# A change to a kernel

A Trainium2 kernel in raw Bass. Each change is traced through the code before it is run; then its result is given, and at the end why.

## The inputs

From the reference program:

~~~python
kernel_name = 'mk_macaron_d1_jaxref_r8_b701f2'
~~~

The reference program's inputs, by name, type and shape:

~~~text
L0_attn_x: float32 [16, 256, 128]
L0_attn_Wq: float32 [128, 512]
L0_attn_Wkv: float32 [128, 128]
L0_attn_Wo: float32 [512, 128]
L0_attn_norm_w: float32 [128]
L0_attn_norm_b: float32 [128]
L0_attn_out_norm_w: float32 [128]
L0_attn_out_norm_b: float32 [128]
L0_ffn_norm1_w: float32 [128]
L0_ffn_norm2_w: float32 [128]
L0_ffn_Wq: float32 [128, 128]
L0_ffn_Wdkv: float32 [64, 128]
L0_ffn_Wuk: float32 [128, 64]
L0_ffn_Wuv: float32 [128, 64]
L0_ffn_Wo: float32 [128, 128]
L0_ffn_ln_g: float32 [64]
L0_ffn_ln_b: float32 [64]
L0_ffn_gate_w: float32 [4, 128]
L0_ffn_gate_b: float32 [4]
L0_ffn_W1: float32 [4, 512, 128]
L0_ffn_b1: float32 [4, 512]
L0_ffn_W2: float32 [4, 128, 512]
L0_ffn_b2: float32 [4, 128]
~~~

## The kernel

This version passes the check below. Parts that the changes do not touch are left out, as marked.

~~~python
from contextlib import ExitStack
import concourse.bass as bass
import numpy as np
from concourse import mybir
F32 = mybir.dt.float32
F32R = mybir.dt.float32r
BF16 = mybir.dt.bfloat16
I32 = mybir.dt.int32
U32 = mybir.dt.uint32
ALU = mybir.AluOpType
ACT = mybir.ActivationFunctionType
AX = mybir.AxisListType
P = 128
NB, SEQ, D = 16, 256, 128
NT = NB * SEQ // P
KT = SEQ // P
MH, MD = 16, 8
HH = MH // 2
LAT = 64
NE, HID = 4, 512
HC = HID // P
AH, AD = 8, 64
PAIRS = AH // 2
# ... lines 24 to 28 left out
ASCALE = float(AD) ** -0.5
def is_int(v):
    return isinstance(v, int)
def due(count):
    return max(count, 0) if is_int(count) else count
def value(eng, count):
    return due(count) if is_int(count) else eng.to_reg(count)
def cols(start, size):
    return slice(start, start + size) if is_int(start) else bass.ds(start, size)
def words(view):
# ... lines 39 to 45 stand in the diff
    pass
X_FIRST = 1
CT = 4
CN = CT * P
CHUNKS = (NB * SEQ + NE * (CN - 1)) // CN
REGION = NB * SEQ
ROW_XN, ROW_U, ROW_X, ROW_ID, ROW_W = 0, D, 2 * D, 3 * D, 3 * D + 8
ROW_BUFS, W_BUFS = 4, 3
# ... lines 54 to 64 left out
def load_inputs(sp, T, A, L):
    tokens = A["x"].rearrange("b (k p) d -> p (b k) d", p=P)
    X = T.X[:, :].rearrange("p (t d) -> p t d", d=D)
    cut = X_FIRST * KT
    sp.dma_start(X[:, 0:cut, :], tokens[:, 0:cut, :]).then_inc(L.first, 16)
    sp.dma_start(T.latent_weights[:, :], A["latent_weights"]).then_inc(L.first, 16)
    sp.dma_start(T.latent_rows[:, :], A["latent_rows"]).then_inc(L.first, 16)
    sp.dma_start(X[:, cut:NT, :], tokens[:, cut:NT, :]).then_inc(L.x, 16)
    sp.dma_start(T.weights[:, :], A["weights"]).then_inc(L.rest, 16)
    sp.dma_start(T.spread[:, :], A["spread"].to_broadcast([P, SPREAD_W])).then_inc(L.rest, 16)
def make_constants(pool, T, L):
# ... lines 76 to 99 left out
    pool.affine_select(out=T.neg[:, :, :], in_=T.neg[:, :, :], compare_op=ALU.is_ge, fill=-BIG, base=0,
                       pattern=[[0, 4], [-1, P]], channel_multiplier=1).then_inc(T.made, 1)
def make_buffers(pool, T, L):
    for buf in range(VA_BUFS):
# ... lines 104 to 106 left out
    for buf in range(VA_BUFS):
        blocks = T.va[buf][:, :].rearrange("p (a c x) -> p a c x", c=3, x=VW)
        ins = pool.memset(blocks[:, :, 0:3:2, MD:MD + 1], 1.0)
# ... lines 110 to 120 left out
SLOTS = len(UNITS)
# ... lines 122 to 124 left out
TURN_ORDER = [turn for s in range(SLOTS) for turn in TURNS[s]]
MISC_BANKS = 3
BANK = {"out_t": 0, "max_t": 1, "wo": 2, "un_t": 0, "gate": 1, "latent": 2, "q": 0, "rank": 1, "latent_t": 2, "v": 0,
        "k": 1, "head_t": 2, "gate_t": 0}
SCORE_SLOTS = {0: (-1, 4), 1: (-1, 5), 2: (0, 0), 3: (0, 1), 4: (0, 2), 5: (0, 3)}
# ... lines 130 to 142 left out
def before(kind, b):
    bank = BANK[kind]
    line = [(k, i + off) for i in range(FIRST_STEP, LAST_STEP) for k, off in TURN_ORDER
            if BANK[k] == bank and 0 <= i + off < NB]
    at = line.index((kind, b))
    return line[at - 1] if at else None
# ... lines 149 to 156 left out
        self.turn = {k: sem(f"mla_{k}_ready") for k, _ in TURN_ORDER}
        self.taken = {k: sem(f"mla_{k}_taken") for k, _ in TURN_ORDER}
# ... lines 159 to 173 left out
        self.exp = [sem(f"mla_exp{v}") for v in range(2)]
        self.masked = [sem(f"mla_masked{g}") for g in range(2)]
        self.ov_full = [sem(f"mla_ov_full{g}") for g in range(2)]
# ... lines 177 to 182 left out
        self.xn = sem("mla_xn")
# ... lines 184 to 186 left out
        self.sorted = [sem(f"mla_sorted{n}") for n in range(2)]
def mla_phase(nc, T, S, base, L=None, A=None):
    tiles = ExitStack()
    with tiles:
        def sb(name, shape, dt=F32):
            return tiles.enter_context(nc.sbuf_tensor(f"mla{base}_{name}", shape, dt))
        def pb(name):
            return tiles.enter_context(nc.psum_tensor(f"mla{base}_{name}", [P, 512], F32))
# ... lines 195 to 212 left out
        mx = [sb(f"mx{n}", [P, KT, MH]) for n in range(2)]
        mt_hi = sb("mt_hi", [MH, SEQ], F32R)
        mt_lo = sb("mt_lo", [MH, SEQ], F32R)
        pr = sb("pr", [P, SLOTS * 2, 512])
        ot = sb("ot", [P, 2, SEQ])
        rec = sb("rec", [P, KT * MH])
# ... lines 219 to 221 left out
        rows = [sb(f"rows{n}", [P, KT, ROW_W]) for n in range(2)]
# ... lines 223 to 240 left out
        ov = pb("ov")
        banks = [pb(f"misc{n}") for n in range(MISC_BANKS)]
        misc = {kind: banks[BANK[kind]] for kind, _ in TURN_ORDER}
        block = tiles.enter_context(nc.Block(f"mla{base}"))
        X = T.X
        def queries(buf, half, used, h, first, size):
            at = h * 2 * SEQ + first
            return T.stack[buf][half * HALF:half * HALF + used, at:at + size]
        def keys(buf, half, used, h, first, size):
            at = (h * 2 + 1) * SEQ + first
# ... lines 251 to 256 left out
        def ok(b):
            return 0 <= b < NB
        def n(b):
            return max(b + base + 1, 0)
# ... lines 261 to 268 left out
        def _(sp):
# ... lines 270 to 403 left out
            def exponentials(b, v):
                for half in range(2):
                    act.wait_ge(S.st_full[half], nu(b, v))
                    act.wait_ge(S.ov_full[v // 3], n(b - 1))
                    act.activation(pr[:, 2 * v + half, :], st[half][:, :], ACT.Exp, scale=MSCALE)\
                        .then_inc(S.exp[half], 1)
# ... lines 410 to 498 left out
            def row_stats(b):
                if L and b == 0:
                    dve.wait_ge(L.first, 3 * 16)
                if L and b == X_FIRST:
                    dve.wait_ge(L.x, 16)
                for k in range(KT):
                    ins = dve.bn_stats(st6[:, k, :], X[:, cols(b * SEQ + k * D, D)])
                ins.then_inc(S.bn, 1)
                dve.wait_ge(S.bn, n(b))
                dve.wait_ge(S.rnorm, n(b - 1))
                for k in range(KT):
                    ins = dve.bn_aggr(mv[:, k, :], st6[:, k, :])
                ins.then_inc(S.stats, 1)
# ... lines 512 to 572 left out
                dve.tensor_tensor(lg[:, :, :], misc["gate"][:, 0:KT * NE].rearrange("p (k e) -> p k e", e=NE),
                                  T.gate_b[:, :].unsqueeze(1).to_broadcast([P, KT, NE]), ALU.add)\
# ... lines 575 to 634 left out
        def _(pe):
# ... lines 636 to 747 left out
            def value_products(b, g):
                if g == 0:
                    pe.wait_ge(S.taken["v"], n(b))
                    pe.wait_ge(S.ov_taken[1], n(b - 1))
                else:
                    pe.wait_ge(S.ov_taken[0], n(b))
                pe.wait_ge(S.masked[g], n(b))
                for kt in range(KT):
                    for half in range(2):
                        for m in range(4):
                            v = 3 * g + (m // 2 if kt == 0 else 2)
                            size = SEQ - kt * P
                            at = (m % 2 if kt == 0 else m) * size
                            block_at = ((kt * HH + 4 * g + m) * 3 + half) * VW
                            ins = pe.matmul(ov[2 * VW * m:2 * VW * (m + 1), kt * P:SEQ],
                                            va[b % VA_BUFS][:, block_at:block_at + 2 * VW],
                                            pr[:, 2 * v + half, at:at + size], start=(kt == 0 and half == 0),
                                            stop=(kt == KT - 1 and half == 1), skip_group_check=True)
                ins.then_inc(S.ov_full[g], 1)
# ... lines 767 to 769 left out
            for i in steps:
                for s in range(SLOTS):
# ... lines 772 to 779 left out
                    off, v = SCORE_SLOTS[s]
# ... lines 781 to 787 left out
        self.rows = [sem(f"moe_rows{n}") for n in range(ROW_BUFS)]
        self.xt_ready = [sem(f"moe_xt_ready{n}") for n in range(2)]
        self.xt = sem("moe_xt")
# ... lines 791 to 797 left out
def moe_phase(nc, T, S, phase, dst):
    tiles = ExitStack()
    with tiles:
        def sb(name, shape, dt=F32):
            return tiles.enter_context(nc.sbuf_tensor(f"moe{phase}_{name}", shape, dt))
        def pb(name):
            return tiles.enter_context(nc.psum_tensor(f"moe{phase}_{name}", [P, 512], F32))
# ... lines 805 to 814 left out
        before = sb("before", [P, CHUNKS])
# ... lines 816 to 823 left out
        rows = [sb(f"rows{n}", [P, CT, ROW_W]) for n in range(ROW_BUFS)]
        xT = [sb(f"xT{n}", [D, CN]) for n in range(2)]
# ... lines 826 to 833 left out
        def n(c):
            return phase * CHUNKS + c + 1
# ... lines 836 to 840 left out
        def _(sp):
# ... lines 842 to 854 left out
        def _(pool):
# ... lines 856 to 867 left out
        def _(act):
            def take_input(c):
                act.wait_ge(S.xt_ready[c % 2], uses(c, 2))
                if c >= 2:
                    act.wait_ge(S.h_full[HC - 1], n(c - 2))
                act.activation(xT[c % 2][:, :], xp[c % 2][:, :], ACT.Copy, scale=T.norm2[:, 0:1]).then_inc(S.xt, 1)
# ... lines 874 to 885 left out
        def _(dve):
# ... lines 887 to 931 left out
            def finish(c):
# ... lines 933 to 939 left out
                dve.tensor_tensor(ys[:, :, :], yb[:, :, :], inputs[:, :, ROW_U:ROW_U + D], ALU.add).then_inc(S.summed, 1)
# ... lines 941 to 943 left out
                dve.scalar_tensor_tensor(o[buf][:, :, :], ys[:, :, :], 0.5, inputs[:, :, ROW_X:ROW_X + D],
                                         op0=ALU.mult, op1=ALU.add).then_inc(S.out, 1)
# ... lines 946 to 953 left out
        def _(pe):
            def turn_input(c):
                buf = c % 2
                pe.wait_ge(S.rows[c % ROW_BUFS], uses(c, ROW_BUFS) * 16)
                if c >= 2:
                    pe.wait_ge(S.xt, n(c - 2))
                for k in range(CT):
                    ins = pe.transpose(xp[buf][:, k * P:(k + 1) * P], rows[c % ROW_BUFS][:, k, ROW_XN:ROW_XN + D], T.ident[:, :])
                ins.then_inc(S.xt_ready[buf], 1)
            def block_in(c, q):
                buf = c % 2
                if q == 0:
                    pe.wait_ge(S.w[c % W_BUFS], uses(c, W_BUFS) * 16)
                    pe.wait_ge(S.xt, n(c))
# ... lines 968 to 981 left out
            for c in range(CHUNKS):
# ... lines 983 to 988 left out
                if c + 1 < CHUNKS:
                    turn_input(c + 1)
# ... lines 991 to 1003 stand in the diff
        self.stats = sem("mqa_stats")
        self.sum_eps = sem("mqa_sum_eps")
        self.load = [sem(f"mqa_load{part}") for part in range(LOADS)]
        self.veps = sem("mqa_veps")
        self.rnorm = sem("mqa_rnorm")
        self.xn = sem("mqa_xn")
        self.turn = {k: sem(f"mqa_{k}_ready") for k, _ in MISC_ORDER}
        self.taken = {k: sem(f"mqa_{k}_taken") for k, _ in MISC_ORDER}
        self.k_hi = sem("mqa_k_hi")
        self.vals = sem("mqa_vals")
# ... lines 1014 to 1028 stand in the diff
        self.o_rnorm = sem("mqa_o_rnorm")
# ... lines 1030 to 1036 stand in the diff
        def sb(name, shape, dt=F32):
            return tiles.enter_context(nc.sbuf_tensor(f"mqa_{name}", shape, dt))
        def pb(name):
            return tiles.enter_context(nc.psum_tensor(f"mqa_{name}", [P, 512], F32))
        st6 = sb("st6", [P, KT, 6])
        mv = sb("mv", [P, KT, 2])
# ... lines 1043 to 1054 stand in the diff
        pr = sb("pr", [P, PR4, KT, SEQ])
        pt = sb("pt", [P, PR4, KT, SEQ])
        oT = sb("oT", [P, PAIRS, SEQ])
        o_sb = sb("o_sb", [P, KT, D])
        ost6 = sb("ost6", [P, KT, 6])
        omv = sb("omv", [P, KT, 2])
        oveps = sb("oveps", [P, KT])
        ors = sb("ors", [P, KT])
# ... lines 1063 to 1072 stand in the diff
        def ok(b):
# ... lines 1074 to 1094 stand in the diff
                iteration(i, i % 2)
            pairs = (NB - 2 - first) // 2
            with eng.Fori(0, pairs) as j:
                iteration(j * 2 + first, 1)
# ... lines 1099 to 1116 stand in the diff
        def _(pool):
# ... lines 1118 to 1124 stand in the diff
                    .then_inc(S.sum_eps, 1)
                pool.wait_ge(S.sum_eps, due(n(b)))
                pool.tensor_tensor(veps[:, 1, :], veps[:, 0, :], mv[:, :, 1], ALU.add).then_inc(S.veps, 1)
                pool.wait_ge(S.veps, due(n(b)))
# ... lines 1129 to 1139 stand in the diff
                pool.tensor_tensor(o_w[:, :, :], o_n[:, :, :], row(T.out_w), ALU.mult).then_inc(S.o_w, 1)
                pool.wait_ge(S.o_w, due(n(b)))
# ... lines 1142 to 1236 stand in the diff
                ins.then_inc(S.stats, 1)
            def norm_rows(b):
                dve.wait_ge(S.rnorm, due(n(b)))
                dve.wait_ge(S.turn["xt"], due(n(b - 1)))
                for k in range(KT):
# ... lines 1242 to 1272 stand in the diff
                ins.then_inc(S.o_stats, 1)
            def out_norm(b):
                dve.wait_ge(S.o_rnorm, due(n(b)))
                dve.wait_ge(S.o_w, due(n(b - 1)))
                for k in range(KT):
                    ins = dve.tensor_scalar(o_n[:, k, :], o_sb[:, k, :], omv[:, k, 0:1], ors[:, k:k + 1],
# ... lines 1279 to 1395 stand in the diff
    inv_freq = (np.float32(1.0) / np.float32(10000.0) ** (np.arange(half, dtype=np.float32) / np.float32(half)))
    angle = np.arange(SEQ, dtype=np.float32)[:, None] * inv_freq[None, :].astype(np.float32)
    cos, sin = np.cos(angle).T, np.sin(angle).T
    cos8 = np.concatenate([cos, cos])
    sin8 = np.concatenate([-sin, sin])
    rows = lambda a: np.ascontiguousarray(np.tile(np.repeat(a, HH, axis=0), (2, 1)), dtype=np.float32)
# ... lines 1402 to 1410 left out
def laid_out(v):
# ... lines 1412 to 1414 left out
    a = {
# ... lines 1416 to 1418 left out
        "wuv": np.ascontiguousarray(by_pair(v["L0_ffn_Wuv"]).T), "wo": np.ascontiguousarray(by_pair(v["L0_ffn_Wo"].T)),
# ... lines 1420 to 1426 stand in the diff
        "norm_w": col(v["L0_attn_norm_w"]), "norm_b": col(v["L0_attn_norm_b"]),
        "out_w": v["L0_attn_out_norm_w"].reshape(1, D), "out_b": v["L0_attn_out_norm_b"].reshape(1, D),
        "norm1": col(v["L0_ffn_norm1_w"]), "ln_g": col(v["L0_ffn_ln_g"]), "ln_b": col(v["L0_ffn_ln_b"]),
    }
    experts = [np.concatenate([v["L0_ffn_W1"][e].T, v["L0_ffn_W2"][e].reshape(D, HC, P).transpose(2, 1, 0).reshape(P, HID),
# ... lines 1432 to 1439 left out
def build(nc, A, out):
    ctx = ExitStack()
    with ctx:
        def sb(name, shape, dt=F32):
            return ctx.enter_context(nc.sbuf_tensor(name, shape, dt))
        def sem(name):
            return ctx.enter_context(nc.semaphore(name))
        T = Tiles()
        T.made = sem("made")
        T.X = sb("X", [P, NT * D])
        def packed(name, rows, widths):
            tile = sb(name, [rows, sum(widths.values())])
            at, views = 0, {}
# ... lines 1453 to 1456 left out
        T.latent_weights, lw = packed("latent_weights", P, LATENT_WEIGHTS)
        T.latent_rows, lr = packed("latent_rows", LAT, LATENT_ROWS)
        T.weights, w = packed("weights", P, WEIGHTS)
        T.spread, sw = packed("spread", P, SPREAD)
        T.wdkv, T.wq, T.wq_swap, T.wo = lw["wdkv"], lw["wq"], lw["wq_swap"], lw["wo"]
        T.cos, T.sin, T.norm1 = lw["cos"], lw["sin"], lw["norm1"]
        T.wuk, T.wuk_swap, T.wuv, T.ln_g, T.ln_b = lr["wuk"], lr["wuk_swap"], lr["wuv"], lr["ln_g"], lr["ln_b"]
        T.norm2, T.gate, T.gate_b = w["norm2"], w["gate"], sw["gate_b"]
        T.awq, T.awk, T.awv, T.awo = w["awq"], w["awk"], w["awv"], w["awo"]
        T.norm_w, T.norm_b, T.out_w, T.out_b = w["norm_w"], w["norm_b"], sw["out_w"], sw["out_b"]
        T.stack = [sb(f"stack{n}", [P, HH * 2 * SEQ], F32R) for n in range(STACKS)]
        T.va = [sb(f"va{n}", [P, KT * HH * 3 * VW]) for n in range(VA_BUFS)]
        T.neghalf = sb("neghalf", [P, 2, KT])
        T.powers = sb("powers", [P, 3, KT])
        T.ident, T.ident_bf = sb("ident", [P, P]), sb("ident_bf", [P, P], BF16)
        T.neg = sb("neg", [P, 4, P], BF16)
        T.before, T.ones_bf = sb("before", [P, P], BF16), sb("ones_bf", [P, P], BF16)
        T.rank, T.regions, T.base = sb("rank", [P, KT, NE]), sb("regions", [P, NE]), sb("base", [P, NE])
        T.steps = sb("steps", [P, NE, REGION // CN])
        T.chunk, T.chunk_rows = sb("chunk", [P, NE - 1, CHUNKS]), sb("chunk_rows", [P, CHUNKS])
        T.spare = sb("spare", [P, CT, ROW_W])
        T.sorted_rows = [nc.dram_tensor(f"sorted_rows{n}", (NE * REGION, ROW_W), F32, kind="Internal").ap()
                         for n in range(2)]
        T.middle = nc.dram_tensor("middle", (NB * SEQ, D), F32, kind="Internal").ap()
        T.experts = A["experts"]
# ... lines 1482 to 1499 left out
~~~

## The check

Each version is built for the chip and then run in the instruction-level simulator with its race detector on. The run must end, and the outputs must be finite and agree with the reference within bounds. A version can fail by a data race, a semaphore race, a deadlock, NaN or inf, wrong values, a read of memory that it has not written, or a refusal by the build. The simulator fills memory that was never written with NaN and refuses most reads of bytes that still belong to an earlier tile.

## Change 1, to the kernel above

~~~diff
--- before.py
+++ after.py
@@ -39,7 +39,7 @@
     return view.bitcast(F32)
 LATENT_WEIGHTS = {"wdkv": LAT, "wq": P, "wq_swap": P, "wo": D, "cos": SEQ, "sin": SEQ, "norm1": 1}
 LATENT_ROWS = {"wuk": P, "wuk_swap": P, "wuv": D, "ln_g": 1, "ln_b": 1}
-WEIGHTS = {"norm2": 1, "gate": NE, "awq": AH * P, "awk": P, "awv": AD, "awo": PAIRS * D, "norm_w": 1, "norm_b": 1}
+WEIGHTS = {"norm2": 1, "gate": NE, "awq": AH * AD, "awk": P, "awv": AD, "awo": PAIRS * D, "norm_w": 1, "norm_b": 1}
 SPREAD = {"gate_b": NE, "out_w": D, "out_b": D}
 SPREAD_W = sum(SPREAD.values())
 class Tiles:
@@ -991,13 +991,10 @@
                 block_out(c, 2)
                 block_out(c, 3)
 PR4 = 4
-PT_LAG = 2
-LOADS = 4
-LOADED_FOR = ((0,), (1, 2, 3))
-Q_SLOTS = {3: 0, 5: 1, 6: 2, 7: 3}
-PAIR_SLOTS = {4: (0, 0), 6: (0, 1), 0: (-1, 2), 2: (-1, 3)}
-MULTI_MISC = {0: ("xt", 1), 2: ("kv", 1), 4: ("wo", -1)}
-MISC_ORDER = [MULTI_MISC[s] for s in sorted(MULTI_MISC)]
+LOADS = 5
+LOAD_BATCHES = (1, 3, 4, 4, 4)
+QUERY_SLOTS = {2: (1, 0), 3: (1, 1), 0: (0, 2), 1: (0, 3)}
+MISC_ORDER = (("xt", 1), ("kv", 1), ("wo", -1))
 class MqaSems:
     def __init__(self, sem):
         self.bn = sem("mqa_bn")
@@ -1014,15 +1011,16 @@
         self.q_ready = sem("mqa_q_ready")
         self.q_hi = sem("mqa_q_hi")
         self.q = sem("mqa_q")
-        self.s_full = [sem(f"mqa_s_full{n}") for n in range(2)]
-        self.mx = [sem(f"mqa_mx{n}") for n in range(2)]
-        self.exp = [sem(f"mqa_exp{n}") for n in range(2)]
-        self.pt_full = [sem(f"mqa_pt_full{n}") for n in range(2)]
-        self.pt_sb = [sem(f"mqa_pt_sb{n}") for n in range(2)]
-        self.ov_full = [sem(f"mqa_ov_full{n}") for n in range(2)]
-        self.ov_sb = [sem(f"mqa_ov_sb{n}") for n in range(2)]
-        self.rec = [sem(f"mqa_rec{n}") for n in range(2)]
-        self.pn = [sem(f"mqa_pn{n}") for n in range(2)]
+        self.s_full = [sem(f"mqa_s_full{m}") for m in range(2)]
+        self.mx = [sem(f"mqa_mx{m}") for m in range(2)]
+        self.exp = [sem(f"mqa_exp{m}") for m in range(2)]
+        self.pt_full = [sem(f"mqa_pt_full{m}") for m in range(2)]
+        self.pt_sb = [sem(f"mqa_pt_sb{m}") for m in range(2)]
+        self.ov_full = sem("mqa_ov_full")
+        self.ov_sb = sem("mqa_ov_sb")
+        self.rec = [sem(f"mqa_rec{m}") for m in range(2)]
+        self.pn = [sem(f"mqa_pn{m}") for m in range(2)]
+        self.pn_last = sem("mqa_pn_last")
         self.o_bn = sem("mqa_o_bn")
         self.o_stats = sem("mqa_o_stats")
         self.o_veps = sem("mqa_o_veps")
@@ -1030,7 +1028,6 @@
         self.o_norm = sem("mqa_o_norm")
         self.o_w = sem("mqa_o_w")
         self.o_b = sem("mqa_o_b")
-        self.x = sem("mqa_x")
 def mqa_phase(nc, T, S):
     tiles = ExitStack()
     with tiles:
@@ -1043,12 +1040,12 @@
         veps = sb("veps", [P, 2, KT])
         rs = sb("rs", [P, KT])
         xn = sb("xn", [P, KT, D])
-        xT = sb("xT", [D, SEQ])
+        xT = [sb(f"xT{n}", [D, SEQ]) for n in range(2)]
         k_hi = [sb(f"k_hi{n}", [P, SEQ], F32R) for n in range(2)]
         k_lo = [sb(f"k_lo{n}", [P, SEQ], F32R) for n in range(2)]
         vals = [sb(f"vals{n}", [P, KT, AD]) for n in range(2)]
-        q_all = [sb(f"q_all{n}", [AD, 2 * SEQ]) for n in range(2)]
-        qst = [sb(f"qst{n}", [P, AH * SEQ], F32R) for n in range(2)]
+        q_hi = sb("q_hi", [P, PAIRS, SEQ], F32R)
+        q_lo = sb("q_lo", [P, PAIRS, SEQ], F32R)
         nmax = sb("nmax", [P, AH, KT])
         sums = sb("sums", [P, AH, KT])
         recs = sb("recs", [P, AH, KT])
@@ -1063,10 +1060,10 @@
         o_n = sb("o_n", [P, KT, D])
         o_w = sb("o_w", [P, KT, D])
         o_b = sb("o_b", [P, KT, D])
-        sp_ = [pb(f"s{n}") for n in range(2)]
+        sp_ = [[pb(f"s{n}{m}") for m in range(2)] for n in range(2)]
         ptp = pb("ptp")
-        ovp = [pb(f"ov{n}") for n in range(2)]
-        qp = [pb(f"q{n}") for n in range(2)]
+        ovp = pb("ov")
+        qp = pb("q")
         misc = pb("misc")
         block = tiles.enter_context(nc.Block("mqa"))
         X = T.X
@@ -1074,21 +1071,8 @@
             return not is_int(b) or 0 <= b < NB
         def n(b):
             return b + 1
-        def nh(b, h):
-            return b * (AH // 2) + (h // 2 + 1)
-        def nq(b, p):
+        def np_(b, p):
             return b * PAIRS + (p + 1)
-        def np_(b, p):
-            return b * (PAIRS // 2) + (p // 2 + 1)
-        def before(i, kind):
-            here = [(k, i + o) for k, o in MISC_ORDER if ok(i + o)]
-            at = [k for k, _ in here].index(kind)
-            if at:
-                return here[at - 1]
-            if is_int(i):
-                old = [(k, i - 1 + o) for k, o in MISC_ORDER if ok(i - 1 + o)]
-                return old[-1] if old else None
-            return MISC_ORDER[-1][0], i + (MISC_ORDER[-1][1] - 1)
         def run(eng, iteration):
             first = 3
             for i in range(-2, first):
@@ -1099,18 +1083,17 @@
                 iteration(j * 2 + (first + 1), 0)
             for i in range(2 * pairs + first, NB + 2):
                 iteration(i, i % 2)
-        def take(eng, copy, b, h):
-            eng.wait_ge(S.pt_full[h % 2], due(nh(b, h)))
-            if h >= PR4:
-                eng.wait_ge(S.ov_full[(h - PR4) // 2 % 2], due(np_(b, (h - PR4) // 2)))
-            else:
-                eng.wait_ge(S.ov_full[(h + AH - PR4) // 2 % 2], due(np_(b - 1, (h + AH - PR4) // 2)))
-            copy(pt[:, h % PR4, :, :].rearrange("p t q -> p (t q)"), ptp[:, :]).then_inc(S.pt_sb[h % 2], 1)
+        def last_pair(i, j):
+            return (i, j - 1) if j else (i - 1, PAIRS - 1)
+        def value_pair(i, j):
+            return (i, j - 2) if j >= 2 else (i - 1, j + PAIRS - 2)
         @block.sync
         def _(sp):
             tokens = T.middle[:, :].rearrange("(t p) d -> p t d", p=P)
+            to = 0
             for part in range(LOADS):
-                at = slice(part * NT // LOADS, (part + 1) * NT // LOADS)
+                at = slice(to, to + LOAD_BATCHES[part] * KT)
+                to = at.stop
                 sp.dma_start(X[:, :].rearrange("p (t d) -> p t d", d=D)[:, at, :], tokens[:, at, :])\
                     .then_inc(S.load[part], 16)
         @block.gpsimd
@@ -1118,7 +1101,6 @@
             def row_factors(b):
                 count0 = value(pool, n(b))
                 count1 = value(pool, n(b - 1))
-                pool.wait_ge(T.made, 1)
                 pool.wait_ge(S.stats, count0)
                 pool.wait_ge(S.xn, count1)
                 pool.tensor_scalar(veps[:, 0, :], mv[:, :, 1], EPS5, EPS5 * EPS5, ALU.mult, ALU.add)\
@@ -1129,11 +1111,15 @@
                 pool.tensor_tensor(rs[:, :], veps[:, 1, :], T.neghalf[:, 0, 0:KT], ALU.pow).then_inc(S.rnorm, 1)
             def out_factors(b):
                 count0 = value(pool, n(b))
-                pool.wait_ge(T.made, 1)
                 pool.wait_ge(S.o_stats, count0)
                 pool.tensor_scalar(oveps[:, :], omv[:, :, 1], EPS5, None, ALU.add).then_inc(S.o_veps, 1)
                 pool.wait_ge(S.o_veps, due(n(b)))
                 pool.tensor_tensor(ors[:, :], oveps[:, :], T.neghalf[:, 0, 0:KT], ALU.pow).then_inc(S.o_rnorm, 1)
+            def last_probabilities(b, p):
+                h = 2 * p + 1
+                pool.wait_ge(S.rec[1], due(np_(b, p)))
+                pool.tensor_scalar(pr[:, h % PR4, 1, :], pr[:, h % PR4, 1, :], recs[:, h, 1:2], None, ALU.mult)\
+                    .then_inc(S.pn_last, 1)
             def finish(b):
                 pool.wait_ge(S.o_norm, due(n(b)))
                 row = lambda t: t[:, :].unsqueeze(1).to_broadcast([P, KT, D])
@@ -1142,95 +1128,94 @@
                 pool.tensor_tensor(o_b[:, :, :], o_w[:, :, :], row(T.out_b), ALU.add).then_inc(S.o_b, 1)
                 pool.wait_ge(S.o_b, due(n(b)))
                 at = cols(b * SEQ, SEQ)
-                pool.tensor_tensor(X[:, at], X[:, at], o_b[:, :, :].rearrange("p k d -> p (k d)"), ALU.add)\
-                    .then_inc(S.x, 1)
-            def lower_queries(b, p, buf):
-                pool.wait_ge(S.q_hi, due(nq(b, p)))
-                low = qst[buf][0:AD, 2 * p * SEQ:(2 * p + 2) * SEQ]
-                pool.tensor_tensor(low, q_all[p % 2][:, :], low.bitcast(F32), ALU.subtract).then_inc(S.q, 1)
+                pool.tensor_tensor(X[:, at], X[:, at], o_b[:, :, :].rearrange("p k d -> p (k d)"), ALU.add)
             def iteration(i, par):
-                for s in range(AH):
-                    if s == 2 and ok(i):
-                        lower_queries(i, PAIRS - 1, par)
-                    if s - 1 in Q_SLOTS and ok(i + 1):
-                        lower_queries(i + 1, Q_SLOTS[s - 1], 1 - par)
-                    if s == 1 and ok(i - 2):
+                for j in range(PAIRS):
+                    if j == 1 and ok(i - 2):
+                        out_factors(i - 2)
+                    if j == 2 and ok(i + 2):
+                        row_factors(i + 2)
+                    if j == 3 and ok(i - 2):
                         finish(i - 2)
-                    if s == 2 and ok(i + 2):
-                        row_factors(i + 2)
-                    if s == 5 and ok(i - 1):
-                        out_factors(i - 1)
+                    if ok(i):
+                        last_probabilities(i, j)
+            pool.wait_ge(T.made, 1)
             run(pool, iteration)
         @block.scalar
         def _(act):
-            def exponentials(b, h):
-                s = h % 2
-                act.wait_ge(S.mx[s], due(nh(b, h)))
-                if h >= PR4:
-                    act.wait_ge(S.pt_full[s], due(nh(b, h - PR4)))
-                else:
-                    act.wait_ge(S.pt_full[s], due(nh(b - 1, h + AH - PR4)))
+            def exponentials(b, p, m):
+                h = 2 * p + m
+                act.wait_ge(S.mx[m], due(np_(b, p)))
+                act.wait_ge(S.pt_full[m], due(np_(b, p) - 2))
                 for t in range(KT):
-                    ins = act.activation(pr[:, h % PR4, t, :], sp_[s][:, t * SEQ:(t + 1) * SEQ], ACT.Exp,
+                    ins = act.activation(pr[:, h % PR4, t, :], sp_[p % 2][m][:, t * SEQ:(t + 1) * SEQ], ACT.Exp,
                                          bias=nmax[:, h, t:t + 1], accum_out=sums[:, h, t:t + 1])
-                ins.then_inc(S.exp[s], 1)
-            def take_transposes(b, h):
-                take(act, lambda dst, src: act.activation(dst, src, ACT.Copy), b, h)
-            def upper_queries(b, p, buf):
-                act.wait_ge(S.q_ready, due(nq(b, p)))
-                act.wait_ge(S.s_full[1], due(nh(b - 2, 2 * p + 1)))
-                act.activation(qst[buf][:, 2 * p * SEQ:(2 * p + 2) * SEQ], qp[p % 2][:, :], ACT.Copy)
-                act.wait_ge(S.q, due(nq(b, p) - 2))
-                act.activation(q_all[p % 2][:, :], qp[p % 2][0:AD, :], ACT.Copy).then_inc(S.q_hi, 1)
+                ins.then_inc(S.exp[m], 1)
+            def take_transposes(b, p, m):
+                act.wait_ge(S.pt_full[m], due(np_(b, p)))
+                act.wait_ge(S.ov_full, due(np_(b, p) - 2))
+                act.activation(pt[:, (2 * p + m) % PR4, :, :].rearrange("p t q -> p (t q)"), ptp[:, :], ACT.Copy)\
+                    .then_inc(S.pt_sb[m], 1)
+            def upper_queries(b, p):
+                act.wait_ge(S.q_ready, due(np_(b, p)))
+                for m in range(2):
+                    act.wait_ge(S.s_full[m], due(np_(b - 1, p)))
+                act.activation(q_hi[:, p, :], qp[:, 0:SEQ], ACT.Copy).then_inc(S.q_hi, 1)
             def take_pair(b, p):
-                act.wait_ge(S.ov_full[p % 2], due(np_(b, p)))
+                act.wait_ge(S.ov_full, due(np_(b, p)))
                 act.wait_ge(S.turn["wo"], due(n(b - 1)))
-                act.activation(oT[:, p, :], ovp[p % 2][:, 0:SEQ], ACT.Copy).then_inc(S.ov_sb[p % 2], 1)
+                act.activation(oT[:, p, :], ovp[:, 0:SEQ], ACT.Copy).then_inc(S.ov_sb, 1)
+            def take_input(b, buf):
+                act.wait_ge(S.turn["xt"], due(n(b)))
+                act.wait_ge(S.q_ready, due(np_(b - 2, PAIRS - 1)))
+                act.activation(xT[buf][:, :], misc[:, 0:SEQ], ACT.Identity, scale=T.norm_w[:, 0:1],
+                               bias=T.norm_b[:, 0:1]).then_inc(S.taken["xt"], 1)
+            def take_keys(b, buf):
+                act.wait_ge(S.turn["kv"], due(n(b)))
+                for m in range(2):
+                    act.wait_ge(S.s_full[m], due(np_(b - 2, PAIRS - 1)))
+                act.wait_ge(S.ov_full, due(np_(b - 2, PAIRS - 1)))
+                act.activation(k_hi[buf][:, :], misc[:, 0:SEQ], ACT.Copy, scale=ASCALE).then_inc(S.k_hi, 1)
+                act.activation(vals[buf][:, :, :].rearrange("p k d -> p (k d)"), misc[:, SEQ:SEQ + KT * AD], ACT.Copy)\
+                    .then_inc(S.vals, 1)
+            def take_output(b):
+                act.wait_ge(S.turn["wo"], due(n(b)))
+                act.wait_ge(S.o_norm, due(n(b - 1)))
+                act.activation(o_sb[:, :, :].rearrange("p k d -> p (k d)"), misc[:, 0:KT * D], ACT.Copy)\
+                    .then_inc(S.taken["wo"], 1)
             def iteration(i, par):
-                for s in range(AH):
-                    if s == 0 and ok(i):
-                        upper_queries(i, PAIRS - 1, par)
-                    if s - 1 in Q_SLOTS and ok(i + 1):
-                        upper_queries(i + 1, Q_SLOTS[s - 1], 1 - par)
-                    h = s - PT_LAG
-                    if h % 2 == 1:
-                        if h >= 0 and ok(i):
-                            take_transposes(i, h)
-                        if h < 0 and ok(i - 1):
-                            take_transposes(i - 1, h + AH)
-                    if ok(i):
-                        exponentials(i, s)
-                    if s == 0 and ok(i + 1):
-                        b = i + 1
-                        act.wait_ge(S.turn["xt"], due(n(b)))
-                        act.wait_ge(S.q_ready, due(nq(b - 1, PAIRS - 1)))
-                        act.activation(xT[:, :], misc[:, 0:SEQ], ACT.Identity, scale=T.norm_w[:, 0:1],
-                                       bias=T.norm_b[:, 0:1]).then_inc(S.taken["xt"], 1)
-                    if s in PAIR_SLOTS:
-                        off, p = PAIR_SLOTS[s]
-                        if ok(i + off):
-                            take_pair(i + off, p)
-                    if s == 2 and ok(i + 1):
-                        b, buf = i + 1, 1 - par
-                        act.wait_ge(S.turn["kv"], due(n(b)))
-                        act.wait_ge(S.s_full[1], due(nh(b - 2, AH - 1)))
-                        act.wait_ge(S.ov_full[1], due(np_(b - 2, PAIRS - 1)))
-                        act.activation(k_hi[buf][:, :], misc[:, 0:SEQ], ACT.Copy, scale=ASCALE)\
-                            .then_inc(S.k_hi, 1)
-                        act.activation(vals[buf][:, :, :].rearrange("p k d -> p (k d)"),
-                                       misc[:, SEQ:SEQ + KT * AD], ACT.Copy).then_inc(S.vals, 1)
+                for j in range(PAIRS):
+                    if j == 0 and ok(i - 2):
+                        take_output(i - 2)
+                    if j == 1 and ok(i + 1):
+                        take_input(i + 1, 1 - par)
+                    if j == 2 and ok(i + 1):
+                        take_keys(i + 1, 1 - par)
+                    b, p = last_pair(i, j)
+                    if ok(b):
+                        take_transposes(b, p, 0)
+                    off, q = QUERY_SLOTS[j]
+                    if ok(i + off):
+                        upper_queries(i + off, q)
+                    for m in range(2):
+                        if ok(i):
+                            exponentials(i, j, m)
+                    if ok(b):
+                        take_transposes(b, p, 1)
+                    b, p = value_pair(i, j)
+                    if ok(b):
+                        take_pair(b, p)
             run(act, iteration)
         @block.vector
         def _(dve):
             def row_stats(b):
                 if is_int(b) and b < 2:
-                    for part in LOADED_FOR[b]:
+                    for part in ((0,), range(1, LOADS))[b]:
                         dve.wait_ge(S.load[part], 16)
                 for k in range(KT):
                     ins = dve.bn_stats(st6[:, k, :], X[:, cols(b * SEQ + k * D, D)])
                 ins.then_inc(S.bn, 1)
                 count0 = value(dve, n(b))
-                dve.wait_ge(T.made, 1)
                 dve.wait_ge(S.bn, count0)
                 for k in range(KT):
                     ins = dve.bn_aggr(mv[:, k, :], st6[:, k, :])
@@ -1242,31 +1227,34 @@
                     ins = dve.tensor_scalar(xn[:, k, :], X[:, cols(b * SEQ + k * D, D)], mv[:, k, 0:1],
                                             rs[:, k:k + 1], ALU.subtract, ALU.mult)
                 ins.then_inc(S.xn, 1)
-            def maximum(b, h):
-                s = h % 2
-                dve.wait_ge(S.s_full[s], due(nh(b, h)))
-                dve.wait_ge(S.exp[s], due(nh(b, h) - (AH // 2)))
-                dve.tensor_reduce(nmax[:, h, :], sp_[s][:, :].rearrange("p (t k) -> p t k", t=KT), AX.X, ALU.max,
-                                  negate=True).then_inc(S.mx[s], 1)
-            def probabilities(b, h):
-                s = h % 2
-                dve.wait_ge(S.exp[s], due(nh(b, h)))
-                dve.reciprocal(recs[:, h, :], sums[:, h, :]).then_inc(S.rec[s], 1)
-                dve.wait_ge(S.rec[s], due(nh(b, h)))
-                for t in range(KT):
+            def maximum(b, p, m):
+                h = 2 * p + m
+                dve.wait_ge(S.s_full[m], due(np_(b, p)))
+                dve.tensor_reduce(nmax[:, h, :], sp_[p % 2][m][:, :].rearrange("p (t k) -> p t k", t=KT), AX.X, ALU.max,
+                                  negate=True).then_inc(S.mx[m], 1)
+            def lower_queries(b, p):
+                dve.wait_ge(S.q_hi, due(np_(b, p)))
+                dve.tensor_tensor(q_lo[:, p, :], qp[:, 0:SEQ], q_hi[:, p, :].bitcast(F32), ALU.subtract).then_inc(S.q, 1)
+            def probabilities(b, p, m):
+                h = 2 * p + m
+                dve.wait_ge(S.exp[m], due(np_(b, p)))
+                dve.reciprocal(recs[:, h, :], sums[:, h, :]).then_inc(S.rec[m], 1)
+                dve.wait_ge(S.rec[m], due(np_(b, p)))
+                for t in range(KT - m):
                     ins = dve.tensor_scalar(pr[:, h % PR4, t, :], pr[:, h % PR4, t, :], recs[:, h, t:t + 1], None,
                                             ALU.mult)
-                ins.then_inc(S.pn[s], 1)
+                ins.then_inc(S.pn[m], 1)
+            def lower_keys(b, buf):
+                dve.wait_ge(S.k_hi, due(n(b)))
+                dve.wait_ge(S.vals, due(n(b)))
+                dve.scalar_tensor_tensor(k_lo[buf][:, :], misc[:, 0:SEQ], ASCALE, k_hi[buf][:, :].bitcast(F32),
+                                         op0=ALU.mult, op1=ALU.subtract).then_inc(S.taken["kv"], 1)
             def out_rows(b):
-                dve.wait_ge(S.turn["wo"], due(n(b)))
-                dve.tensor_copy(o_sb[:, :, :].rearrange("p k d -> p (k d)"), misc[:, 0:KT * D])\
-                    .then_inc(S.taken["wo"], 1)
                 dve.wait_ge(S.taken["wo"], due(n(b)))
                 for k in range(KT):
                     ins = dve.bn_stats(ost6[:, k, :], o_sb[:, k, :])
                 ins.then_inc(S.o_bn, 1)
                 count0 = value(dve, n(b))
-                dve.wait_ge(T.made, 1)
                 dve.wait_ge(S.o_bn, count0)
                 for k in range(KT):
                     ins = dve.bn_aggr(omv[:, k, :], ost6[:, k, :])
@@ -1279,117 +1267,116 @@
                                             ALU.subtract, ALU.mult)
                 ins.then_inc(S.o_norm, 1)
             def iteration(i, par):
-                for s in range(AH):
-                    if ok(i):
-                        maximum(i, s)
-                    if s == 3 and ok(i + 1):
-                        b, buf = i + 1, 1 - par
-                        dve.wait_ge(S.k_hi, due(n(b)))
-                        dve.wait_ge(S.vals, due(n(b)))
-                        dve.scalar_tensor_tensor(k_lo[buf][:, :], misc[:, 0:SEQ], ASCALE,
-                                                 k_hi[buf][:, :].bitcast(F32), op0=ALU.mult, op1=ALU.subtract)\
-                            .then_inc(S.taken["kv"], 1)
-                    if s and ok(i):
-                        probabilities(i, s - 1)
-                    if s == 0 and ok(i - 1):
-                        probabilities(i - 1, AH - 1)
-                    h = s - PT_LAG
-                    if s == 4 and ok(i - 1):
-                        out_rows(i - 1)
-                    if s == 7 and ok(i - 1):
-                        out_norm(i - 1)
-                    if h % 2 == 0:
-                        if h >= 0 and ok(i):
-                            take(dve, dve.tensor_copy, i, h)
-                        if h < 0 and ok(i - 1):
-                            take(dve, dve.tensor_copy, i - 1, h + AH)
-                    if s == 5 and ok(i + 2):
+                for j in range(PAIRS):
+                    for m in range(2):
+                        if ok(i):
+                            maximum(i, j, m)
+                    off, q = QUERY_SLOTS[j]
+                    if ok(i + off):
+                        lower_queries(i + off, q)
+                    if j == 2 and ok(i + 1):
+                        lower_keys(i + 1, 1 - par)
+                    for m in range(2):
+                        if ok(i):
+                            probabilities(i, j, m)
+                    if j == 0 and ok(i - 2):
+                        out_rows(i - 2)
+                    if j == 1 and ok(i + 2):
+                        row_stats(i + 2)
+                    if j == 2 and ok(i - 2):
+                        out_norm(i - 2)
+                    if j == 3 and ok(i + 2):
                         norm_rows(i + 2)
-                    if s == 4 and ok(i + 2):
-                        row_stats(i + 2)
+            dve.wait_ge(T.made, 1)
             run(dve, iteration)
         @block.tensor
         def _(pe):
-            def scores(b, h, buf):
-                s = h % 2
-                pe.wait_ge(S.q, due(nq(b, h // 2)))
-                if h == 0:
+            def scores(b, p, buf):
+                pe.wait_ge(S.q, due(np_(b, p)))
+                if p == 0:
                     pe.wait_ge(S.taken["kv"], due(n(b)))
-                pe.wait_ge(S.exp[s], due(nh(b, h) - 1))
+                for m in range(2):
+                    pe.wait_ge(S.exp[m], due(np_(b, p) - 2))
                 for t in range(KT):
-                    q = qst[buf][:, h * SEQ + t * P:h * SEQ + (t + 1) * P]
-                    out = sp_[s][:, t * SEQ:(t + 1) * SEQ]
-                    pe.matmul(out, q, k_lo[buf][:, :], start=(t == 0), stop=False, skip_group_check=True)
-                    ins = pe.matmul(out, q, k_hi[buf][:, :], start=False, stop=(t == KT - 1),
-                                    skip_group_check=True)
-                ins.then_inc(S.s_full[s], 1)
-            def transposes(b, h):
-                s = h % 2
-                pe.wait_ge(S.pn[s], due(nh(b, h)))
-                pe.wait_ge(S.pt_sb[1 - s], due(nh(b, h - 1) if h else nh(b - 1, AH - 1)))
+                    for r, (q, k) in enumerate(((q_lo, k_hi[buf]), (q_hi, k_lo[buf]), (q_hi, k_hi[buf]))):
+                        for m in range(2):
+                            rows = slice(AD * m, AD * (m + 1))
+                            ins = pe.matmul(sp_[p % 2][m][:, t * SEQ:(t + 1) * SEQ], q[rows, p, t * P:(t + 1) * P],
+                                            k[rows, :], start=(t == 0 and r == 0), stop=(t == KT - 1 and r == 2),
+                                            skip_group_check=True)
+                            if t == KT - 1 and r == 2:
+                                ins.then_inc(S.s_full[m], 1)
+            def transposes(b, p, m):
+                h = 2 * p + m
+                pe.wait_ge(S.pn[m], due(np_(b, p)))
+                if m:
+                    pe.wait_ge(S.pn_last, due(np_(b, p)))
+                    pe.wait_ge(S.pt_sb[0], due(np_(b, p)))
+                else:
+                    pe.wait_ge(S.pt_sb[1], due(np_(b, p) - 1))
                 for kt in range(KT):
                     for t in range(KT):
                         at = kt * SEQ + t * P
-                        ins = pe.transpose(ptp[:, at:at + P], pr[:, h % PR4, t, kt * P:(kt + 1) * P],
-                                           T.ident[:, :])
-                ins.then_inc(S.pt_full[s], 1)
+                        ins = pe.transpose(ptp[:, at:at + P], pr[:, h % PR4, t, kt * P:(kt + 1) * P], T.ident[:, :])
+                ins.then_inc(S.pt_full[m], 1)
+            def queries(b, p, buf):
+                pe.wait_ge(S.taken["xt"], due(n(b)))
+                pe.wait_ge(S.q, due(np_(b, p) - 1))
+                pe.matmul(qp[:, 0:SEQ], T.awq[:, p * P:(p + 1) * P], xT[buf][:, :], start=True, stop=True)\
+                    .then_inc(S.q_ready, 1)
             def value_products(b, p, buf):
-                for s in range(2):
-                    pe.wait_ge(S.pt_sb[s], due(nh(b, 2 * p + s)))
-                pe.wait_ge(S.ov_sb[p % 2], due(np_(b, p) - 1))
+                for m in range(2):
+                    pe.wait_ge(S.pt_sb[m], due(np_(b, p)))
+                pe.wait_ge(S.ov_sb, due(np_(b, p) - 1))
                 for kt in range(KT):
                     for m in range(2):
-                        ins = pe.matmul(ovp[p % 2][AD * m:AD * (m + 1), 0:SEQ], vals[buf][:, kt, :],
+                        ins = pe.matmul(ovp[AD * m:AD * (m + 1), 0:SEQ], vals[buf][:, kt, :],
                                         pt[:, (2 * p + m) % PR4, kt, :], start=(kt == 0), stop=(kt == KT - 1),
                                         skip_group_check=True)
-                ins.then_inc(S.ov_full[p % 2], 1)
-            def turn(kind, b):
-                if kind == "xt":
-                    pe.wait_ge(S.xn, due(n(b)))
-                    for k in range(KT):
-                        ins = pe.transpose(misc[:, k * P:(k + 1) * P], xn[:, k, :], T.ident[:, :])
-                elif kind == "kv":
-                    pe.matmul(misc[:, 0:SEQ], T.awk[:, :], xT[:, :], start=True, stop=True)
-                    for k in range(KT):
-                        ins = pe.matmul(misc[:, SEQ + k * AD:SEQ + (k + 1) * AD], xT[:, k * P:(k + 1) * P],
-                                        T.awv[:, :], start=True, stop=True)
-                else:
-                    for r in range(2):
-                        pe.wait_ge(S.ov_sb[r], due(np_(b, PAIRS - 2 + r)))
-                    for k in range(KT):
-                        for p in range(PAIRS):
-                            ins = pe.matmul(misc[:, k * D:(k + 1) * D], oT[:, p, k * P:(k + 1) * P],
-                                            T.awo[:, p * D:(p + 1) * D], start=(p == 0), stop=(p == PAIRS - 1))
-                return ins
+                ins.then_inc(S.ov_full, 1)
+            def turn_input(b):
+                pe.wait_ge(S.taken["wo"], due(n(b - 3)))
+                pe.wait_ge(S.xn, due(n(b)))
+                for k in range(KT):
+                    ins = pe.transpose(misc[:, k * P:(k + 1) * P], xn[:, k, :], T.ident[:, :])
+                ins.then_inc(S.turn["xt"], 1)
+            def keys_and_values(b, buf):
+                pe.wait_ge(S.taken["xt"], due(n(b)))
+                pe.matmul(misc[:, 0:SEQ], T.awk[:, :], xT[buf][:, :], start=True, stop=True)
+                for k in range(KT):
+                    ins = pe.matmul(misc[:, SEQ + k * AD:SEQ + (k + 1) * AD], xT[buf][:, k * P:(k + 1) * P],
+                                    T.awv[:, :], start=True, stop=True)
+                ins.then_inc(S.turn["kv"], 1)
+            def output(b, k):
+                if k == 0:
+                    pe.wait_ge(S.taken["kv"], due(n(min(b + 2, NB - 1) if is_int(b) else b + 2)))
+                    pe.wait_ge(S.ov_sb, due(np_(b, PAIRS - 1)))
+                for p in range(PAIRS):
+                    ins = pe.matmul(misc[:, k * D:(k + 1) * D], oT[:, p, k * P:(k + 1) * P],
+                                    T.awo[:, p * D:(p + 1) * D], start=(p == 0), stop=(p == PAIRS - 1))
+                if k == KT - 1:
+                    ins.then_inc(S.turn["wo"], 1)
             def iteration(i, par):
-                for s in range(AH):
+                for j in range(PAIRS):
                     if ok(i):
-                        scores(i, s, par)
-                    if s in MULTI_MISC:
-                        kind, off = MULTI_MISC[s]
-                        if ok(i + off):
-                            prev = before(i, kind)
-                            if prev:
-                                pe.wait_ge(S.taken[prev[0]], due(n(prev[1])))
-                            turn(kind, i + off).then_inc(S.turn[kind], 1)
-                    if s in Q_SLOTS and ok(i + 1):
-                        b, p = i + 1, Q_SLOTS[s]
-                        pe.wait_ge(S.taken["xt"], due(n(b)))
-                        pe.wait_ge(S.q_hi, due(nq(b, p) - 2))
-                        for m in range(2):
-                            h2 = 2 * p + m
-                            ins = pe.matmul(qp[p % 2][:, m * SEQ:(m + 1) * SEQ], T.awq[:, h2 * P:(h2 + 1) * P],
-                                            xT[:, :], start=True, stop=True)
-                        ins.then_inc(S.q_ready, 1)
-                    h = s - PT_LAG
-                    if h < 0 and ok(i - 1):
-                        transposes(i - 1, h + AH)
-                    if s in PAIR_SLOTS:
-                        off, p = PAIR_SLOTS[s]
-                        if ok(i + off):
-                            value_products(i + off, p, (par + off) % 2)
-                    if h >= 0 and ok(i):
-                        transposes(i, h)
+                        scores(i, j, par)
+                    b, p = last_pair(i, j)
+                    if ok(b):
+                        transposes(b, p, 0)
+                    off, q = QUERY_SLOTS[j]
+                    if ok(i + off):
+                        queries(i + off, q, (par + off) % 2)
+                    c, v = value_pair(i, j)
+                    if ok(c):
+                        value_products(c, v, par if c is i else 1 - par)
+                    if ok(b):
+                        transposes(b, p, 1)
+                    if j == 0 and ok(i + 1):
+                        turn_input(i + 1)
+                    if j == 1 and ok(i + 1):
+                        keys_and_values(i + 1, 1 - par)
+                    if j >= 2 and ok(i - 1):
+                        output(i - 1, j - 2)
             run(pe, iteration)
 def rotary_tables():
     half = MD // 2
@@ -1420,7 +1407,7 @@
         "wdkv": np.ascontiguousarray(v["L0_ffn_Wdkv"].T), "cos": cos, "sin": sin,
         "norm2": col(v["L0_ffn_norm2_w"]), "gate": np.ascontiguousarray(v["L0_ffn_gate_w"].T),
         "gate_b": v["L0_ffn_gate_b"].reshape(1, NE),
-        "awq": np.ascontiguousarray(np.repeat(v["L0_attn_Wq"].reshape(D, AH, 1, AD), 2, axis=2).reshape(D, AH * P)),
+        "awq": np.ascontiguousarray(v["L0_attn_Wq"].reshape(D, AH * AD)),
         "awk": np.ascontiguousarray(np.concatenate([v["L0_attn_Wkv"][:, :AD]] * 2, axis=1)),
         "awv": np.ascontiguousarray(v["L0_attn_Wkv"][:, AD:]),
         "awo": np.ascontiguousarray(v["L0_attn_Wo"].reshape(PAIRS, P, D).transpose(1, 0, 2).reshape(P, PAIRS * D)),
~~~

### Trace

Step 1. The hunks in order.
- `WEIGHTS` and the `"awq"` input: width goes from AH*P=1024 to AH*AD=512.
- Constants: `LOADS` 5, `LOAD_BATCHES`, `QUERY_SLOTS`, a tuple `MISC_ORDER`.
- `MqaSems`: `ov_full` and `ov_sb` become single semaphores, `pn_last` is new, `x` goes.
- Buffers: `xT` doubled, `q_all`/`qst` replaced by `q_hi`/`q_lo`.
- PSUM: four score banks, one each of `ptp`, `ov`, `q`, `misc`.
- Helpers: `np_` counts four pairs per batch; `last_pair` and `value_pair` are new; `before`, `nh`, `nq`, `take` go.
- Sync: the loads are cut by `LOAD_BATCHES`.
- Pool: `lower_queries` leaves, `last_probabilities` arrives, the two `T.made` waits become one at the front.
- Scalar, vector and tensor streams are rewritten over j in 0..3 (PAIRS=4).

Step 2. Space. PSUM is 4+1+1+1+1 = 8 banks of 512 fp32, which exactly fills the eight banks of 2 KiB that the Trainium skill's page on PSUM gives. In SBUF `qst` (16 KiB) and `q_all` (4 KiB) leave, while `q_hi` and `q_lo` (4 KiB each) and 1 KiB of `xT` arrive, and `awq` loses 2 KiB. The total shrinks.

Step 3. Loads. `LOAD_BATCHES` sums to 1+3+4+4+4 = 16 batches = 32 token tiles, equal to NT. `row_stats(0)` waits for part 0 and `row_stats(1)` for parts 1 to 4, so every later batch is loaded too.

Step 4. Are the operands legal? `lower_queries` reads one PSUM tensor (`qp`) and one SBUF tensor. Pool's `last_probabilities` touches only `pr` and `recs`, both SBUF. The score matmuls use rows 0:64 and 64:128, and m=0 and m=1 write different banks, so two row tiles do not share a bank. No refusal is seen.

Step 5. Query flow. `QUERY_SLOTS` gives (i,2) at j=0, (i,3) at j=1, (i+1,0) at j=2, (i+1,1) at j=3, so the counts rise in order. `scores(i,2)` at j=2 waits for `S.q >= np_(i,2)`, whose matmul was issued at j=0. `queries` waits `S.q >= np_(b,p)-1`, so DVE has read `qp` before it is overwritten. This part is consistent.

Step 6. Score banks and `pr`. `scores(b,p)` waits `S.exp[m] >= np_(b,p)-2`, which is the previous user of `sp_[p % 2]`. `exponentials` waits `S.pt_full[m] >= np_(b,p)-2`, the previous reader of the same `pr` slot. The half given to Pool, t=1 of the odd head, is awaited by `pe.wait_ge(S.pn_last, ...)`. These close.

Step 7. Does `misc` lose a guard in the first trips? At i=0 no `output` has been issued yet, so `turn_input(1)` waits for `taken["wo"]` at 0, beside its wait for `xn`. However, `scores(0,0)` before it on the tensor queue waits `S.taken["kv"] >= 1`, so `lower_keys(0)` has finished with the bank. The same holds at i=1 through `scores(1,0)`. At i=16, `output(15,0)` waits `S.ov_sb >= 64`; `take_pair(15,3)` follows `take_output(14)` on scalar, whose queue the Trainium skill calls strict FIFO, and `take_pair(15,p)` itself waits for `turn["wo"] >= 15`. No conflict is found there by issue order, though completion would carry the rest.

Step 8. The `oT` path, which now has one `ovp` bank. Quoted lines:
- PE `value_products`: `pe.wait_ge(S.ov_sb, due(np_(b, p) - 1))`.
- ACT `take_pair`: `act.wait_ge(S.turn["wo"], due(n(b - 1)))`, then the copy with `.then_inc(S.ov_sb, 1)`.
- PE `output`: `if k == KT - 1: ins.then_inc(S.turn["wo"], 1)`, called by `if j >= 2 and ok(i - 1): output(i - 1, j - 2)`.

Question: can `take_pair(i,0)` get its `wo` count before the tensor queue needs its `ov_sb`?

Trip i=0. `take_pair(0,p)` waits for `n(-1)` = 0, which holds at once. `value_products(0,0)` and `(0,1)` run at j=2 and j=3, and `(0,2)` and `(0,3)` at j=0 and j=1 of i=1. `S.ov_sb` reaches 4 after `take_pair(0,3)`. No block occurs.

Trip i=1, tensor queue. At j=2 the order is `scores(1,2)`, `transposes(1,1,0)`, `queries(2,0)`, `value_products(1,0)`, `transposes(1,1,1)`, `output(0,0)`. `value_products(1,0)` waits `ov_sb >= np_(1,0)-1` = 4, which is met. `output(0,0)` waits `ov_sb >= 4`, also met, but k=0 increments nothing.

At j=3 the order is `scores(1,3)`, `transposes(1,2,0)`, `queries(2,1)`, then `value_products(1,1)`, since `value_pair(1,3)` returns (1,1). It waits `S.ov_sb >= np_(1,1)-1` = 4+2-1 = 5. `output(0,1)`, which raises `turn["wo"]` to 1, comes after it in the same trip.

Trip i=1, scalar queue. At j=2, `value_pair(1,2)` is (1,0), so `take_pair(1,0)` runs. It waits `S.turn["wo"] >= n(0)` = 1 before it may raise `ov_sb` from 4 to 5.

Step 9. Can another increment break this? The only `then_inc(S.ov_sb, 1)` is in `take_pair`, and the only one on `S.turn["wo"]` is in `output` at k=1. For `wo` to reach 1, the tensor queue must pass `value_products(1,1)`, which needs `ov_sb` at 5; for `ov_sb` to reach 5, scalar must pass `take_pair(1,0)`, which needs `wo` at 1. PE issues its matmuls in program order, and a wait on its queue holds what follows. The cycle is closed whatever the timing.

Step 10. Does anything stop sooner? At i=-2 to 0 the waits on `xn`, `xt`, `kv` and `q` have their producers in earlier trips or slots: `norm_rows(0)` at i=-2, `turn_input(0)` and `keys_and_values(0)` at i=-1. `take_keys` waits for `s_full` and `ov_full` of b-2, at most zero there. `xT[buf]` is freed by `q_ready` of b-2. `value_products` with `par if c is i else 1 - par` picks the right `vals`. No earlier failure shows.

Step 11. Weighing. No race, illegal operand or unwritten read was found before i=1. The circular wait between `value_products(1,1)` on tensor and `take_pair(1,0)` on scalar, through `output(0,1)`, is certain on every schedule, and both queues would stop at i=1. The forecast is a deadlock.

Verdict before the run: it deadlocks (chance of passing: 4 in 100).

### Result

The version deadlocked.

~~~text
DeadlockException: Deadlock detected!
simulate(): machine quiescent with 33 timeline(s) still parked — deadlock:
  core 0 I-10600: parked on SemWait { wait: SyncWait { sync_type: semaphore, id: 235, ant_name: Some("mqa_ov_sb"), wait_mode: sem_ge_imm, wait_value: Some(5), wait_reg: None }, receive_overhead_ns: 29 }
  core 0 I-11731: parked on SemWait { wait: SyncWait { sync_type: semaphore, id: 97, ant_name: Some("barrier_Pool_Activation_PE_DVE_SP_release"), wait_mode: sem_ge_imm, wait_value: Some(1), wait_reg: None }, receive_overhead_ns: 0 }
  core 0 I-8516: parked on SemWait { wait: SyncWait { sync_type: semaphore, id: 237, ant_name: Some("mqa_rec1"), wait_mode: sem_ge_imm, wait_value: Some(8), wait_reg: None }, receive_overhead_ns: 35 }
[cut]
~~~

## Trying a fix

Step 9 found this cycle: the message's `mqa_ov_sb` wait for 5 is `value_products(1,1)`, held ahead of `output(0,1)`. A repair must raise `turn["wo"]` before that wait; issuing both halves of `output` at j=2 does so and keeps the guard on `oT`.

~~~diff
--- before.py
+++ after.py
@@ -1376,6 +1376,7 @@
                     if j == 1 and ok(i + 1):
                         keys_and_values(i + 1, 1 - par)
-                    if j >= 2 and ok(i - 1):
-                        output(i - 1, j - 2)
+                    if j == 2 and ok(i - 1):
+                        for k in range(KT):
+                            output(i - 1, k)
             run(pe, iteration)
 def rotary_tables():
~~~

At j=2 `output(0,0)` needs only `ov_sb` at 4 and `taken["kv"]` at 3, both reachable without `take_pair(1,0)`. Its k=1 half then raises `turn["wo"]`, so `ov_sb` can reach 5. Counts, banks and space stay as they were. The early use of `misc` follows `taken["kv"]`, and in the last trips `ov_sb`. The remaining risk is a fault in the loop trips or the tail that the deadlock hid. Chance of passing: 80 in 100.

The patched version passed the check.

The run confirms that issuing both halves of `output` at j=2 cures the deadlock and that no fault behind it trips the check; the patched version was not run on a chip. It gives up the spread of `output` over j=2 and j=3. "A repair must raise `turn["wo"]` before that wait" is too strong: a second `oT` buffer, with `take_pair` waiting one batch further back, could break the cycle at its other half.

## Why change 1 failed

The rule is that a wait must not stand, in its own queue, ahead of the instruction on which its release depends. It follows from the order in which each queue keeps its waits and instructions, as used in steps 7 and 9. Before the change `MULTI_MISC` and `PAIR_SLOTS` shared slot 4, and the tensor queue issued `turn("wo")` of batch i-1 ahead of `value_products(i,0)`.

A chip would hang too (not run): both are program semaphores, and the Trainium skill's page on hangs lists unsatisfiable waits as a cause.

The trace in hindsight. The forecast of a deadlock was right, and steps 8 and 9 decided it. Recounted and agreeing: 16 batches of loads, eight PSUM banks, 64 for `np_(15, 3)`, and 15 for the `wo` wait of `take_pair(15,p)`. The closing words of step 7, "completion would carry the rest", were not tested by the failing run, which stopped at i=1. The patched version went through i=16 without a race on `misc`, which agrees with them. The failing run also agrees with step 10 that no earlier wait blocks. The trace named no second fault, and the patched version showed none.

To carry over. When a reschedule moves a producer to later slots or leaves one buffer where there were two, list each queue's order for the first trip with a predecessor. Then follow each wait back through the other queues, and check that its release does not need an instruction that stands behind that wait in its own queue.
